# A change to a kernel

A Trainium2 kernel in raw Bass. Each change is traced through the code before it is run; then its result is given, and at the end why.

## The inputs

From the reference program:

~~~python
kernel_name = 'mk_seq_preln_d1_jaxref_r8_3473b1'
~~~

The reference program's inputs, by name, type and shape:

~~~text
L0_attn_tokens: float32 [16, 256, 128]
L0_attn_Wqg: float32 [128, 1280]
L0_attn_Wkv: float32 [128, 1280]
L0_attn_Wout: float32 [1024, 128]
L0_ffn_gate_kernel: float32 [128, 16]
L0_ffn_gate_bias: float32 [16]
L0_ffn_w_gate: float32 [16, 128, 64]
L0_ffn_w_up: float32 [16, 128, 64]
L0_ffn_w_down: float32 [16, 64, 128]
L0_ffn_sw_gate: float32 [128, 128]
L0_ffn_sw_up: float32 [128, 128]
L0_ffn_sw_down: float32 [128, 128]
~~~

## The kernel

This version passes the check below. Parts that the changes do not touch are left out, as marked.

~~~python
import math
from contextlib import ExitStack
import concourse.bass as bass
from concourse import mybir
F32 = mybir.dt.float32
F32R = mybir.dt.float32r
I32 = mybir.dt.int32
ALU = mybir.AluOpType
ACT = mybir.ActivationFunctionType
AX = mybir.AxisListType
P = 128
EPS_LN = 1e-5
INV_EPS = 1e12
MIN_NORM2 = 1e-24
RSQRT_MAGIC = 1597463007.0
SCALE = 2.5
SENTINEL = -2.0e38
def kernel_body(nc, tokens, Wqg, Wkv, Wout, gate_kernel, gate_bias,
                               w_gate, w_up, w_down, sw_gate, sw_up, sw_down, out):
    B, N, D = tokens.shape
    E, _, M = w_gate.shape
    T = N // P
    DV = 64
    H = Wout.shape[0] // DV
    DK = Wqg.shape[1] // H - DV
    NP = H // 2
    EC = E // 2
    FC = EC + 1
    NG = 4
    EG = E // NG
    TOP_K = 4
    HK = H * DK
    HV = H * DV
    SLOTS = NP
    assert D == P and T == 2 and DK == 16 and 2 * M == P and 2 * DV == P and H == E == 16 and FC == 9
    SKIP = ("-", "skip", 0)
    FILL = [
# ... lines 38 to 46 left out
    ENDS = {
# ... lines 48 to 53 left out
            [("L", "xT", 0), ("P", "qs", 2), ("P", "ks", 1)], [("P", "qs", 3), ("P", "ks", 2)], [("P", "g", 0)], [], [],
        ],
        0: [
            [], [("P", "qk", 0), ("P", "qk", 1), ("A", "g", 1)], [("P", "v", 0), ("A", "g", 2), ("P", "v", 1)],
            [("P", "v", 2), ("A", "g", 3)], [("P", "v", 3), ("N", "ones", 0), ("L", "xT", 0)],
            [("N", "nT", 0), ("L", "qk", 0), ("L", "qk", 1)], [("P", "g", 0), ("L", "v", 0), ("P", "g", 1)],
            [("L", "v", 1), ("L", "v", 2), SKIP],
        ],
        1: [
            [("A", "g", 2), ("P", "v", 3), ("N", "ones", 0)], [("N", "nT", 0), ("A", "g", 3)], [("F", "gu", 0), ("P", "g", 0), ("P", "g", 1)],
            [("O", "rT", 0), ("P", "g", 2), ("O", "rB", 0), ("O", "rB", 1)],
            [("L", "xT", 0), ("P", "g", 3), ("O", "rB", 2), ("O", "rB", 3)], [("L", "qk", 0), ("O", "y", 0), ("O", "y", 1)], [("L", "qk", 1), ("L", "v", 0)],
            [("L", "v", 1), ("O", "x2T", 0), ("L", "v", 2)],
        ],
        2: [[("F", "lg", 0), ("P", "v", 3), ("N", "ones", 0)], [("N", "nT", 0), ("P", "g", 0)]] + FILL[2:-1] + [FILL[-1] + [SKIP, SKIP]],
        B - 1: [
            [("F", "lg", 0), ("N", "ones", 0)], [("N", "nT", 0), ("D", "y2", 0), ("D", "y2", 1)],
            [("F", "gu", 0), ("F", "gu", 1), ("F", "gu", 2)], [("O", "rT", 0), ("F", "gu", 3), ("O", "rB", 0), ("O", "rB", 1)],
            [("F", "cD", 0), ("F", "gu", 4), ("F", "gu", 5), ("O", "rB", 2), ("O", "rB", 3)], [("O", "y", 0), ("O", "y", 1)],
            [("F", "gu", 6), ("F", "gu", 7)], [("F", "gu", 8), ("O", "x2T", 0), SKIP],
        ],
        B: [
            [("F", "lg", 0), ("N", "ones", 0), ("F", "gu", 0), ("N", "nT", 0), ("D", "y2", 0), ("F", "gu", 1), ("F", "gu", 2),
             ("D", "y2", 1), ("F", "gu", 3), ("F", "gu", 4), ("O", "rT", 0), ("F", "gu", 5), ("O", "rB", 0), ("O", "rB", 1),
             ("F", "gu", 6), ("F", "cT", 0), ("O", "rB", 2), ("O", "rB", 3), ("F", "gu", 7), ("F", "cB", 0), ("O", "y", 0),
             ("F", "cB", 1), ("F", "cB", 2), ("O", "y", 1), ("F", "cB", 3), ("F", "gu", 8), ("F", "y2", 0), ("F", "y2", 1),
             ("O", "x2T", 0), SKIP, SKIP, SKIP],
        ] + [[]] * (SLOTS - 1),
        B + 1: [
            [("F", "lg", 0), ("F", "gu", 0), ("F", "gu", 1), ("F", "gu", 2), ("F", "gu", 3), ("F", "gu", 4), ("F", "gu", 5),
             ("F", "gu", 6), ("F", "cT", 0), ("F", "w2", 0), ("F", "gu", 7), ("F", "cB", 0), ("F", "cB", 1), ("F", "gu", 8),
# ... lines 85 to 88 left out
    def fill(s):
        return ENDS.get(s, FILL)
    def order(s):
        return [job for slot in fill(s) for job in slot]
    assert all(len(plan) == SLOTS and sum(len(slot) for slot in plan) % 4 == 0 for plan in (FILL, *ENDS.values()))
    OFFSET = {"L": 2, "P": 1, "N": 1, "A": 0, "O": -1, "F": -2, "D": -3}
    JOBS = {"xT": 1, "qk": 2, "qs": NP // 2, "kf": 1, "ks": NP // 2 - 1, "v": 4, "g": 4, "ones": 1, "nT": 1, "rT": 1, "rB": 4, "y": 2,
            "x2T": 1, "lg": 1, "gu": FC, "cD": 1, "cT": 1, "cB": 4, "y2": 2}
    BY_DMA = B - 2
    def chunk(b, j):
        return (j - 1) % FC if b == B - 1 else j
    def gated_by_pool(b, j):
        return b == B - 2 or (b == B - 1 and j < 5)
    def gated_so_far(b, j):
        return FC * (b - B + 2) + j + 1
    def nth(kind, b):
        return b - BY_DMA if kind in ("cT", "cB") else b
    def stages(s):
        on = {k for k, d in OFFSET.items() if k != "N" and 0 <= s + d < B}
        return on | {"N"} if on & {"P", "O"} else on
    FIRST_STEP, LAST_STEP = -2, B + 2
    with ExitStack() as ctx:
        def sb(name, shape, dt=F32):
            return ctx.enter_context(nc.sbuf_tensor(name, shape, dt))
        def sem(name):
            return ctx.enter_context(nc.semaphore(name))
# ... lines 115 to 140 left out
        qk_rows = [nc.dram_tensor(f"qk_rows{q}", [2 * 2 * NP * 2 * DK, N], F32, kind="Internal").ap() for q in range(2)]
# ... lines 142 to 150 left out
        c_rows = nc.dram_tensor("c_rows", [2, NP * N], F32, kind="Internal").ap()
# ... lines 152 to 156 left out
        it = sb("it", [P, FC, N])
# ... lines 158 to 162 left out
        def activations(b):
            return it_other if b == B - 2 else it
# ... lines 165 to 170 left out
        NS = T * H
# ... lines 172 to 180 left out
        EB = E + 8
# ... lines 182 to 185 left out
        ps_s = [ctx.enter_context(nc.psum_tensor(f"ps_s{k}", [P, 512], F32)) for k in range(2)]
        ps_a = ctx.enter_context(nc.psum_tensor("ps_a", [P, 512], F32))
        ps_d = ctx.enter_context(nc.psum_tensor("ps_d", [P, 512], F32))
        ps_f = [ctx.enter_context(nc.psum_tensor(f"ps_f{k}", [P, 512], F32)) for k in range(4)]
        def scratch(at, shape):
            n = math.prod(shape)
            flat = ps_d[:, at:at + n]
            if len(shape) == 1:
                return flat
            names = "abc"[:len(shape)]
            return flat.rearrange(f"p ({' '.join(names)}) -> p {' '.join(names)}", **dict(zip(names[1:], shape[1:])))
# ... lines 197 to 205 left out
        def place_banks(s):
            bank.clear()
            for n, job in enumerate(order(s)):
                bank[job] = bank[job[1:]] = ps_f[n % 4]
        x_loaded, x_back = ([sem(f"{name}{q}") for q in range(2)] for name in ("x_loaded", "x_back"))
        w_loaded = [sem(f"w_loaded{k}") for k in range(4)]
        c_loaded = sem("c_loaded")
        out_stored = sem("out_stored")
        consts_pool, consts_dve = sem("consts_pool"), sem("consts_dve")
        w_hi, w_lo = sem("w_hi"), sem("w_lo")
        done = {k: sem(f"{k}_done") for k in JOBS}
        read = {k: sem(f"{k}_read") for k in JOBS}
        scores_done, values_done = sem("scores_done"), sem("values_done")
        relu_done, probs_done = sem("relu_done"), sem("probs_done")
        a2_done, aw_done = sem("a2_done"), sem("aw_done")
        ln1_ready, xh_ready, rstd1_ready, rstd2_ready = sem("ln1_ready"), sem("xh_ready"), sem("rstd1_ready"), sem("rstd2_ready")
        qk_squared = sem("qk_squared")
        high_copied, qk_first, qk_second = sem("high_copied"), sem("qk_first"), sem("qk_second")
        qk_stored, qk_loaded = [sem(f"qk_stored{q}") for q in range(2)], [sem(f"qk_loaded{q}") for q in range(2)]
        sums_done, vs_ready, v_normed = sem("sums_done"), sem("vs_ready"), sem("v_normed")
        gate_ready = sem("gate_ready")
        n_ready, tanh_n, r_ready = sem("n_ready"), sem("tanh_n"), sem("r_ready")
        ln2_ready, x2t_ready, x2h_ready = sem("ln2_ready"), sem("x2t_ready"), sem("x2h_ready")
        silu_done, c_ready = sem("silu_done"), sem("c_ready")
        c_stored, c_spread, it_scaled, ch_t = sem("c_stored"), sem("c_spread"), sem("it_scaled"), sem("ch_t")
        pool_gated = sem("pool_gated")
        ch_l, ch_p, ch_o, ch_n, ch_f = (sem(f"ch_{k}") for k in "lponf")
        ch_norms = sem("ch_norms")
        rstd_copied = sem("rstd_copied")
        block = ctx.enter_context(nc.Block())
        def run_flat(step):
            for s in range(FIRST_STEP, LAST_STEP + 1):
                place_banks(s)
                step(s, s % 2, stages(s), s)
        def wait(eng, semaphore, value):
            if not isinstance(value, int) or value > 0:
                eng.wait_ge(semaphore, value)
        def broadcast(ap, shape, at):
            return ap.unsqueeze(at).broadcast_to(shape)
        QK_LOADS, HALF_LOADS = 12 * 16, 16 * 16
        def stores(b):
            return (b + 1) // 2
        def whole_loads(b):
            return b // 2
        def low_parts_alone(b):
            return b in (1, 2)
        def squares_at(j):
            return sq[:, (j % 2) * 512:(j % 2 + 1) * 512]
        @block.sync
        def _(sp):
            def load_x(b, q):
                sp.dma_start(x_in[q][:], tokens[b].rearrange("(t p) d -> p t d", p=P)).then_inc(x_loaded[q], 16)
            load_x(0, 0)
            sp.dma_start(big[:, 0:HK + HV], Wqg).then_inc(w_loaded[0], 16)
            sp.dma_start(big[:, HK + HV:2 * (HK + HV)], Wkv).then_inc(w_loaded[3], 16)
# ... lines 261 to 266 left out
            def load_experts():
                base = 0
                for k, w, sw in ((1, w_gate, sw_gate), (2, w_up, sw_up)):
                    sp.dma_start(raw_experts[:, base:base + E * M].rearrange("p (e m) -> p e m", m=M),
                                 w.rearrange("e h m -> h e m")).then_inc(w_loaded[k], 16)
                    sp.dma_start(raw_experts[:, base + E * M:base + FC * P], sw).then_inc(w_loaded[k], 16)
                    base += FC * P
            def load_half(half, ready):
                rows = qk_rows[1].rearrange("(l a k e d) n -> l a e d k n", l=2, a=2, e=2, d=DK)
                for e in range(2):
                    for slot in range(4):
                        at = 64 * e + DK * slot
                        for a, l in enumerate((slot // 2, slot % 2)):
                            sp.dma_start(qkt[1][at:at + DK, a, NG * half:NG * half + NG, :].bitcast(F32),
                                         rows[l, a, e][:, NG * half:NG * half + NG, :]).then_inc(ready, 16)
            def store_qk(b, q):
                wait(sp, qk_loaded[q], whole_loads(b - 2) * QK_LOADS)
                if b == 3:
                    sp.wait_ge(qk_first, HALF_LOADS)
                    sp.wait_ge(qk_second, HALF_LOADS)
                rows = qk_rows[q].rearrange("(l p) n -> p l n", p=P)
                sp.dma_start(rows, qk_parts[:].rearrange("p l a c n -> p (l a c) n").bitcast(F32))\
                  .then_inc(qk_stored[q], 16)
            def load_qk(q):
                rows = qk_rows[q].rearrange("(l a k e d) n -> l a e d k n", l=2, a=2, e=2, d=DK)
                both = qk_rows[q].rearrange("(l m e d) n -> l e d m n", l=2, e=2, d=DK)
                for e in range(2):
                    for slot in range(4):
                        at = 64 * e + DK * slot
                        dst = qkt[q][at:at + DK, :, :, :].bitcast(F32)
                        lq, lk = slot // 2, slot % 2
                        if lq == lk:
                            sp.dma_start(dst.rearrange("p a k n -> p (a k) n"), both[lq, e]).then_inc(qk_loaded[q], 16)
                        else:
                            sp.dma_start(dst[:, 0], rows[lq, 0, e]).then_inc(qk_loaded[q], 16)
                            sp.dma_start(dst[:, 1], rows[lk, 1, e]).then_inc(qk_loaded[q], 16)
            def spread_combine(b):
                sp.wait_ge(read["cD"], b + 1)
                wait(sp, c_spread, 32 * b)
                sp.dma_start(c_rows.rearrange("e (c n) -> (e c) n", n=N), ctr[:]).then_inc(c_stored, 16)
                sp.wait_ge(c_stored, 16 * b + 16)
                wait(sp, it_scaled, 4 * b)
                for e in range(2):
                    sp.dma_start(cb[64 * e:64 * e + 64, :, :].rearrange("p c n -> p (c n)"),
                                 c_rows[e:e + 1, :].broadcast_to([64, NP * N])).then_inc(c_spread, 16)
            def step(s, q, on, at):
                if "D" in on:
                    sp.wait_ge(read["y2"], (s - 2) * 2)
                    sp.dma_start(out[s - 3].rearrange("(t p) d -> p t d", p=P), o_sb[:])\
                      .then_inc(out_stored, 16)
                if "A" in on:
                    wait(sp, read["y"], 2 * (s - 1))
                    sp.dma_start(x_res[q][:], tokens[s].rearrange("(t p) d -> p t d", p=P)).then_inc(x_back[q], 16)
                if "F" in on and at < B:
                    spread_combine(s - 2)
                if "L" in on:
                    b = s + 2
                    if b + 2 < B:
                        sp.wait_ge(ln1_ready, b + 1)
                        load_x(b + 2, q)
                    if b > 0:
                        sp.wait_ge(read["qk"], 2 * b + 2)
                        store_qk(b, q)
                        sp.wait_ge(qk_stored[q], stores(b) * 16)
                        wait(sp, scores_done, 16 * (b - 1))
                        if b == 1:
                            load_half(0, qk_first)
                            load_half(1, qk_second)
                            load_experts()
                        else:
                            load_qk(q)
            for s in range(FIRST_STEP, LAST_STEP + 1):
                step(s, s % 2, stages(s), s)
            sp.wait_ge(out_stored, 16 * B)
        @block.gpsimd
        def _(pool):
            n = [0]
            def built(ins):
                n[0] += 1
                ins.then_inc(consts_pool, 1)
                pool.wait_ge(consts_pool, n[0])
            built(pool.memset(minus_half[:], -0.5))
            built(pool.memset(ident[:], 0.0))
            built(pool.affine_select(out=ident[:], in_=ident[:], compare_op=ALU.not_equal, fill=1.0, base=0,
                                     pattern=[[-1, P]], channel_multiplier=1))
            built(pool.memset(qkt[1][:, 0].bitcast(F32), 0.0))
# ... lines 353 to 371 left out
            def select_table():
                built(pool.memset(selraw, 0.0))
                for row in (0, H, 64, 64 + H):
                    view = selraw.rearrange("k c (e m) -> k c e m", e=2)
                    built(pool.affine_select(out=view, in_=view, compare_op=ALU.not_equal, fill=1.0, base=-row,
                                             pattern=[[-2, NP], [-1, 2], [0, DV]], channel_multiplier=1))
            def square(s, h):
                wait(pool, values_done, 8 * s + (h - 4) // 2 + 1)
                pool.wait_ge(relu_done, 16 * s + h + 1)
                pool.tensor_tensor(p[h % 4][:], r[h % 2][:], r[h % 2][:], ALU.mult).then_inc(probs_done, 1)
            def root(dst, src, ready):
                pool.tensor_tensor(dst[:], src[:], minus_half[:].broadcast_to([P, T]), ALU.pow).then_inc(ready, 1)
            def gate_up_copies(b):
                for j in range(FC):
                    if gated_by_pool(b, j):
                        part = activations(b)[:, chunk(b, j), :]
                        pool.wait_ge(read["gu"], FC * b + j + 1)
                        pool.tensor_tensor(part, part, cb[:, j % NP, :], ALU.mult).then_inc(pool_gated, 1)
            def scale_values(b, half, ts):
                pool.wait_ge(vs_ready, b + 1)
                pool.wait_ge(read["v"], 4 * b + 4)
                for t in ts:
                    view = v[b % 3][:, t, half * 512:(half + 1) * 512].rearrange("p (h d) -> p h d", d=DV)
                    scale = vs[:, t, half * NP:(half + 1) * NP]
                    pool.tensor_tensor(view, view, broadcast(scale, [P, NP, DV], 2), ALU.mult).then_inc(v_normed, 1)
            def step(s, q, on, at):
                if at in (B, B + 1):
                    gate_up_copies(s - 2)
                for k in range(SLOTS):
                    if "A" in on:
                        for h in (2 * k, 2 * k + 1):
                            if (at, k) != (0, 0):
                                square(s, h)
                    if k == (0 if at < 0 else 1) and "L" in on:
                        pool.wait_ge(ch_l, 3 * (s + 3))
                        root(rstd1, var1, rstd1_ready)
                    if (at, k) == (-2, 1):
                        tables()
                    if (at, k) == (-1, 1):
                        select_table()
                        square(0, 0)
                        square(0, 1)
                    if "P" in on and k == (7 if at == 0 else 4):
                        scale_values(s + 1, 0, (0, 1))
                    if "A" in on and k in (0, 1):
                        scale_values(s, 1, (k,))
                    if k == 6 and "O" in on:
                        pool.wait_ge(ch_n, 3 * s)
                        root(rstd2, var2, rstd2_ready)
                    if "F" in on and at < B and k in (6, 7):
                        b = s - 2
                        for j in ((0,), (1, 2, 3))[k - 6]:
                            pool.wait_ge(read["gu"], FC * b + 2 * j + 2)
                            pool.wait_ge(c_spread, 32 * b + 32)
                            part = it[:, 2 * j:2 * j + 2, :]
                            pool.tensor_tensor(part, part, cb[:, 2 * j:2 * j + 2, :], ALU.mult).then_inc(it_scaled, 1)
            run_flat(step)
        @block.tensor
        def _(pe):
            pe.wait_ge(consts_dve, 1)
            weights = {"qk": 2, "v": 3, "g": 4, "lg": 5, "y": 5, "y2": 5, "gu": 7}
            BUSY = {(-2, "xT", 0): 18, (-2, "qk", 0): 7, (-2, "qk", 1): 2, (-2, "v", 0): 5}
            def keep_busy(n):
                for _ in range(n):
                    pe.matmul(ps_s[0][:, 0:N], rt[:, 0:P], rt[:], start=True, stop=True)
            def three(dst, stat, mov):
                pe.matmul(dst, stat[0], mov[0], start=True, stop=False)
                pe.matmul(dst, stat[0], mov[1], start=False, stop=False)
                return pe.matmul(dst, stat[1], mov[0], start=False, stop=True)
            def product(dst, stat, mov, start, stop, apart):
                if not apart:
                    return pe.matmul(dst, stat, mov, start=start, stop=stop)
                for half in (slice(0, 64), slice(64, 128)):
                    last = pe.matmul(dst[half], stat[:, half], mov, start=start, stop=stop)
                return last
            def filler(stage, kind, j, s, q, on, at):
# ... lines 448 to 527 left out
                elif kind == "y":
                    for c in range(NP):
                        if b < B - 1 and c % 4 == 0:
                            pe.wait_ge(read["rB"], 4 * b + c // 2 + 2)
                        if b == B - 1 and j == 0 and c % 2 == 0:
                            pe.wait_ge(read["rB"], 4 * b + c // 2 + 1)
                        last = product(ps[:, 0:D], heads3[b % 3][:, c, tok[j]], wout[:, c, :], c == 0, c == NP - 1, apart)
                elif kind == "x2T":
# ... lines 536 to 542 left out
                elif kind == "gu":
                    if j == 0:
                        pe.wait_ge(read["x2T"], b + 1)
                    cols = slice(chunk(b, j) * P, (chunk(b, j) + 1) * P)
                    three(ps[:, 0:N], (weg[0][:, cols], weg[1][:, cols]), (x2h[:], x2l[:]))
                    last = three(ps[:, N:2 * N], (weu[0][:, cols], weu[1][:, cols]), (x2h[:], x2l[:]))
                else:
                    for c in range(FC):
                        if b < BY_DMA:
                            if c < EC and c % 2 == 0:
                                pe.wait_ge(it_scaled, 4 * b + c // 2 + 1)
                            if c == EC:
                                pe.wait_ge(read["gu"], FC * b + FC)
                        elif c == EC:
                            pe.wait_ge(pool_gated, gated_so_far(b, FC - 1 if b == B - 2 else 0))
# ... lines 558 to 561 left out
            def last_rows(i):
                for c in ([EC], [0, 1], [2, 3], [4, 5], [6, 7])[i]:
                    if c == EC:
                        pe.wait_ge(relu_done, 16 * B)
                        pe.wait_ge(pool_gated, gated_so_far(B - 1, 0))
                    elif c % 2 == 0:
                        pe.wait_ge(read["cB"], 4 * nth("cB", B - 1) + c // 2 + 1)
                    for t in range(T):
                        last = pe.matmul(ps_s[t][:, 0:D], it[:, c, t * P:(t + 1) * P], wdown[:, c, :],
                                         start=(c == EC), stop=(c == EC - 1))
                        if c == EC - 1:
                            last.then_inc(done["y2"], 1)
            def wait_for_bank(n, s, at):
                m, d = n - 4, 0
                while True:
                    if m < 0:
                        d -= 1
                        m += len(order(at + d))
                    stage, kind, j = order(at + d)[m]
                    if stage in stages(at + d) and kind != "w2":
                        break
                    if at + d < FIRST_STEP:
                        return
                    m -= 4
                wait(pe, read[kind], nth(kind, s + d + OFFSET[stage]) * JOBS[kind] + j + 1)
            def scores(b, q, k):
                if b == 0 and k % 2 == 0:
                    pe.wait_ge(read["qs"], k // 2 + 1)
                    pe.wait_ge(read["kf" if k == 0 else "ks"], max(1, k // 2))
                elif b == 1 and k % NG == 0:
                    pe.wait_ge(qk_first if k == 0 else qk_second, HALF_LOADS)
                elif b > 1 and k == 0:
                    pe.wait_ge(qk_loaded[q], whole_loads(b) * QK_LOADS)
                for t in range(T):
                    for e in range(2):
                        if t == 0:
                            wait(pe, relu_done, 16 * b + 2 * k + e - 1)
                        rows = slice(64 * e, 64 * e + 64)
                        last = pe.matmul(ps_s[e][:, t * N:(t + 1) * N],
                                         qkt[q][rows, 1, k, t * P:(t + 1) * P], qkt[q][rows, 0, k, :],
                                         start=True, stop=True)
                        if t == T - 1:
                            last.then_inc(scores_done, 1)
            def step(s, q, on, at):
                if at == FIRST_STEP + 1:
                    pe.wait_ge(consts_pool, 14)
                if at == 1:
                    pe.wait_ge(consts_dve, 3)
                n = 0
                for k in range(SLOTS):
                    for stage, kind, j in fill(at)[k]:
                        if kind == "w2":
                            last_rows(j)
                        elif stage in on:
                            keep_busy(BUSY.get((at, kind, j), 0))
                            if (at, kind) == (FIRST_STEP, "xT"):
                                pe.wait_ge(consts_pool, 3)
                            wait_for_bank(n, s, at)
                            filler(stage, kind, j, s, q, on, at)
                        n += 1
                    if (at, k) == (-1, 0):
                        scores(0, 0, 0)
                    if k < SLOTS - 1:
                        if "A" in on:
                            scores(s, q, k + 1)
                    elif "A" in stages(at + 1) and at >= 0:
                        scores(s + 1, 1 - q, 0)
                    if "A" in on:
                        wait(pe, aw_done, 8 * s + k)
                        if k in (0, 4):
                            pe.wait_ge(v_normed, 4 * s + (2 if k == 0 else 4))
                        for t in range(T):
                            for e in range(2):
                                h = 2 * k + e
                                if t == 0:
                                    pe.wait_ge(probs_done, 16 * s + h + 1)
                                last = pe.matmul(ps_a[64 * e:64 * e + 64, 0:N],
                                                 v[s % 3][:, t, h * DV:(h + 1) * DV], p[h % 4][:, t * N:(t + 1) * N],
                                                 start=(t == 0), stop=(t == T - 1))
                        last.then_inc(values_done, 1)
            run_flat(step)
        @block.scalar
        def _(act):
# ... lines 645 to 649 left out
            def heads(w, c):
                return w.rearrange("p (h c) -> p h c", c=c)
            act.activation(heads(wqk[0][:, 0:HK], DK), gq[:, :, 0:DK], ACT.Copy).then_inc(w_hi, 1)
            def key_value_weights():
                act.wait_ge(w_loaded[3], 16)
                act.activation(heads(wqk[0][:, HK:2 * HK], DK), kv[:, :, 0:DK], ACT.Copy).then_inc(w_hi, 1)
                act.activation(heads(wv[0][:], DV), kv[:, :, DK:], ACT.Copy).then_inc(w_hi, 1)
            def gate_weights():
                act.activation(heads(wg[0][:], DV), gq[:, :, DK:], ACT.Copy).then_inc(w_hi, 1)
            def expert_weights():
                act.wait_ge(w_loaded[1], 32)
                act.activation(weg[0][:], raw_experts[:, 0:FC * P], ACT.Copy).then_inc(w_hi, 1)
                act.wait_ge(w_loaded[2], 32)
                act.activation(weu[0][:], raw_experts[:, FC * P:2 * FC * P], ACT.Copy).then_inc(w_hi, 1)
            def rectify(s, k):
                for h in (2 * k, 2 * k + 1):
                    wait(act, probs_done, 16 * s + h - 1)
                    act.wait_ge(scores_done, 16 * s + h + 1)
                    act.activation(r[h % 2][:], ps_s[h % 2][:], ACT.Relu).then_inc(relu_done, 1)
            def gates(stage, j, s):
                b = s + OFFSET[stage]
                dst = heads3[b % 3][:, 2 * j:2 * j + 2, :]
                act.wait_ge(read["g"], 4 * b + j + 1)
                act.activation(dst, dst, ACT.Tanh).then_inc(gate_ready, 1)
            def evacuate(stage, kind, j, s, q):
                b = s + OFFSET[stage]
# ... lines 676 to 678 left out
                if kind == "xT":
                    wait(act, done["g"], 4 * (b - 1))
                    act.wait_ge(done[kind], count)
                    act.activation(xh[b % 2][:], ps[:, 0:N], ACT.Copy).then_inc(xh_ready, 1)
                elif kind == "qk":
                    whole = ps[:].rearrange("p (c n) -> p c n", n=N)
                    if not low_parts_alone(b):
                        wait(act, qk_stored[1 - b % 2], stores(b - 1) * 16)
                        act.wait_ge(done[kind], count)
                        act.activation(qk_parts[:, 0, j, :, :], whole, ACT.Copy)
                    act.wait_ge(done[kind], count)
                    wait(act, done["ones"], b)
                    act.activation(qk_sq[:, j, :, :], whole, ACT.Square).then_inc(qk_squared, 1)
                elif kind in ("qs", "ks"):
# ... lines 693 to 695 left out
                elif kind == "v":
                    if j == 0:
                        wait(act, values_done, 8 * (b - 2))
                    act.wait_ge(done[kind], count)
                    act.activation(v[b % 3][:, j // 2, (j % 2) * 512:(j % 2 + 1) * 512], ps[:], ACT.Copy)
                    wait(act, sums_done, 4 * b + j - 1)
                    act.activation(squares_at(j), ps[:], ACT.Square).then_inc(read[kind], 1)
                elif kind == "g":
                    if j == 0:
                        wait(act, done["y"], 2 * (b - 2))
                    act.wait_ge(done[kind], count)
                    dst = heads3[b % 3][:, 2 * j:2 * j + 2, :]
                    act.activation(dst, ps[:].rearrange("p (c n) -> p c n", n=N), ACT.Silu).then_inc(read[kind], 1)
                elif kind == "ones":
                    act.wait_ge(done[kind], count)
                    act.activation(n2row[:], ps[:, 0:N], ACT.Copy).then_inc(read[kind], 1)
                elif kind in ("rT", "cT"):
                    spread, uses = (rt, "rB") if kind == "rT" else (ct, "cB")
                    wait(act, done[uses], 4 * nth(uses, b))
                    act.wait_ge(done[kind], count)
                    rows = slice(0, (6 if kind == "rT" else 2) * H)
                    act.activation(spread[rows, :], ps[rows, 0:N], ACT.Copy).then_inc(read[kind], 1)
                elif kind == "cD":
                    wait(act, c_stored, 16 * b)
                    act.wait_ge(done[kind], count)
                    act.activation(ctr[:], ps[0:E, 0:N], ACT.Copy).then_inc(read[kind], 1)
                elif kind == "x2T":
                    wait(act, done["gu"], FC * b)
                    act.wait_ge(done[kind], count)
                    act.activation(x2t, ps[:, 0:N], ACT.Copy).then_inc(x2t_ready, 1)
# ... lines 726 to 729 left out
                elif kind == "gu":
                    if j == 0:
                        if b == B - 2:
                            wait(act, done["y"], 2 * b + 2)
                        else:
                            wait(act, done["y2"], 2 * min(b, B - 2))
                    act.wait_ge(done[kind], count)
                    act.activation(activations(b)[:, chunk(b, j), :], ps[:, 0:N], ACT.Silu).then_inc(silu_done, 1)
                    if gated_by_pool(b, j):
                        wait(act, pool_gated, gated_so_far(b, j) - NP)
                        act.activation(cb[:, j % NP, :], ps[:, N:2 * N], ACT.Copy).then_inc(read[kind], 1)
            def step(s, q, on, at):
                for k in range(SLOTS):
                    if "A" in on:
                        if (at, k) != (0, 0):
                            rectify(s, k)
                    if ("A" in on and k > 0) or ("O" in on and k == 0):
                        pair, b = (k - 1, s) if k > 0 else (NP - 1, s - 1)
                        if pair == 0:
                            if at == 0:
                                act.wait_ge(w_lo, 4)
                            else:
                                wait(act, done["ones"], s + 2)
                        act.wait_ge(values_done, 8 * b + pair + 1)
                        act.activation(a2[:, pair, :], ps_a[:, 0:N], ACT.Square).then_inc(a2_done, 1)
                    if at == 1 and k == 4:
                        expert_weights()
                    for stage, kind, j in fill(at)[k]:
                        if stage in on and kind != "w2":
                            evacuate(stage, kind, j, s, q)
                            if kind == "g" and stage == "A":
                                gates(stage, j, s)
                        if (kind, j) == ("xT", 0) and at == FIRST_STEP:
                            key_value_weights()
                        if (kind, j) == ("v", 3) and at == FIRST_STEP + 1:
                            rectify(0, 0)
                            gate_weights()
                        if (kind, j) == ("gu", 1 if at == B else 0) and "O" in on:
                            act.wait_ge(n_ready, s)
                            act.activation(nn[:], nn[:], ACT.Tanh).then_inc(tanh_n, 1)
                    for stage, kind, j in fill(at)[k - 1] if k > 0 else ():
                        if kind == "g" and stage in on and stage == "P":
                            gates(stage, j, s)
            run_flat(step)
        @block.vector
        def _(dve):
            class Chain:
                def __init__(self, semaphore, per, b):
                    self.semaphore, self.per, self.b, self.n = semaphore, per, b, 0
                def __call__(self, ins, apart=False):
                    self.n += 1
                    assert self.n <= self.per
                    ins.then_inc(self.semaphore, 1)
                    dve.wait_ge(self.semaphore, self.b * self.per + self.n)
                    if apart:
                        dve.memset(carrier[:], 0.0)
                def end(self):
                    assert self.n == self.per, self.n
            def seed(link):
                m, y = ss[:], roots
                link(dve.tensor_single_scalar(y.bitcast(I32), m.bitcast(I32), 1, ALU.logical_shift_right))
                link(dve.tensor_scalar(y.bitcast(I32), y.bitcast(I32), -1.0, RSQRT_MAGIC, ALU.mult, ALU.add))
            def newton(link):
                m, y, t = ss[:], roots, half_m[:]
                link(dve.tensor_tensor(t, m, y, ALU.mult))
                link(dve.scalar_tensor_tensor(out=t, in0=t, scalar=-0.5, in1=y, op0=ALU.mult, op1=ALU.mult))
                link(dve.scalar_tensor_tensor(out=y, in0=t, scalar=1.5, in1=y, op0=ALU.add, op1=ALU.mult))
            NORM_OPS, P_OPS, O_OPS, F_OPS = 11, 2, 4, 17
            def row_stats(link, x, st, mv, var):
                for t in range(T):
                    last = dve.bn_stats(st[:, t, :], x[:, t, :])
                link(last, apart=True)
                for t in range(T):
                    last = dve.bn_aggr(mv[:, t, :], st[:, t, :])
                link(last)
                link(dve.tensor_scalar(var[:], mv[:, :, 1], EPS_LN, None, ALU.add))
            copies = [0]
            def normed_rows(which, x, mv, rstd, dst, ready):
                seen = rstd_seen[which]
                copies[0] += 1
                dve.tensor_copy(seen, rstd[:]).then_inc(rstd_copied, 1)
                dve.wait_ge(rstd_copied, copies[0])
                for t in range(T):
                    last = dve.scalar_tensor_tensor(out=dst[:, t, :], in0=x[:, t, :], scalar=mv[:, t, 0:1],
                                                    in1=seen[:, t:t + 1].broadcast_to([P, D]),
                                                    op0=ALU.subtract, op1=ALU.mult)
                last.then_inc(ready, 1)
            n = [0]
            def built(ins):
                n[0] += 1
                ins.then_inc(consts_dve, 1)
                dve.wait_ge(consts_dve, n[0])
# ... lines 822 to 836 left out
            def rest(k, w, raw, c):
                dve.wait_ge(w_hi, k)
                lo, hi = w[1], w[0]
                if c:
                    lo, hi = lo.rearrange("p (h c) -> p h c", c=c), hi.rearrange("p (h c) -> p h c", c=c)
                dve.tensor_tensor(lo, raw, hi.bitcast(F32), ALU.subtract).then_inc(w_lo, 1)
            def select_table():
                dve.wait_ge(consts_pool, 19)
                built(dve.tensor_copy(sel[:], selraw))
            def expert_weights():
                rest(5, [w[:] for w in weg], raw_experts[:, 0:FC * P], 0)
                rest(6, [w[:] for w in weu], raw_experts[:, FC * P:2 * FC * P], 0)
            def route_bias():
                dve.wait_ge(c_loaded, 80)
                dve.tensor_scalar(bias_too, bias[:], 0.5, None, ALU.add).then_inc(w_lo, 1)
                dve.wait_ge(w_lo, 5)
            def first_keys():
                dve.wait_ge(done["kf"], 1)
                dve.tensor_copy(qkt[0][:, 1, 0:2, :], bank[("kf", 0)][:].rearrange("p (c n) -> p c n", n=N))                   .then_inc(read["kf"], 1)
            def low_parts(j, b, stage="L"):
                ps = bank[(stage, "qk", j)]
                if low_parts_alone(b):
                    if b == 1:
                        dve.wait_ge(done["qs"], NP // 2)
                        dve.wait_ge(done["ks"], NP // 2 - 1)
                    else:
                        dve.wait_ge(qk_stored[1], 16)
                    dve.wait_ge(qk_squared, 2 * b + j + 1)
                    dve.tensor_copy(qk_parts[:, 0, j, :, :], ps[:].rearrange("p (c n) -> p c n", n=N))\
                       .then_inc(high_copied, 1)
                    dve.wait_ge(high_copied, 2 * b - 2 + j + 1)
                dve.wait_ge(qk_squared, 2 * b + j + 1)
                dve.tensor_tensor(qk_parts[:, 1, j, :, :], ps[:].rearrange("p (c n) -> p c n", n=N),
                                  qk_parts[:, 0, j, :, :].bitcast(F32), ALU.subtract).then_inc(read["qk"], 1)
            def sums(j, b):
                t, half = divmod(j, 2)
                dve.wait_ge(read["v"], 4 * b + j + 1)
                dve.tensor_reduce(ssv[:, t, half * NP:(half + 1) * NP],
                                  squares_at(j).rearrange("p (h d) -> p h d", d=DV), AX.X, ALU.add)\
                   .then_inc(sums_done, 1)
            def head_sums(P_on, O_on, s):
                dve.wait_ge(done["nT"], s + 2)
                sums = bank[("nT", 0)][:, 0:T * 3 * H].rearrange("p (t h) -> p t h", t=T)
                if O_on:
                    last = dve.tensor_copy(n2.rearrange("p (t h) -> p t h", t=T), sums[:, :, 0:H])
                if P_on:
                    last = dve.tensor_scalar(ssqk[:], sums[:, :, H:3 * H], MIN_NORM2, None, ALU.max)
                last.then_inc(read["nT"], 1)
            def norms_start(link, P_on, O_on, s):
                if P_on:
                    dve.wait_ge(sums_done, 4 * s + 8)
                dve.wait_ge(read["nT"], s + 2)
                seed(link)
            def head_norms(link, b, c):
                c = c[:].rearrange("p t h -> p (t h)")
                link(dve.tensor_tensor(n_too, n2, rn2, ALU.mult))
                dve.tensor_tensor(nn[:], n_too, c, ALU.mult).then_inc(n_ready, 1)
                link(dve.scalar_tensor_tensor(out=bound, in0=c, scalar=INV_EPS, in1=rn2, op0=ALU.mult, op1=ALU.min))
                dve.wait_ge(n_ready, b + 1)
            def query_key_norms(link, c):
                dve.reciprocal(c[:], ssqk[:, :, 0:H])
                link(dve.reciprocal(rk2[:], ssqk[:, :, H:2 * H]))
            def value_scales(link, b, c):
                link(dve.tensor_scalar(rnv, rnv, INV_EPS, None, ALU.min))
                if b > 0:
                    query_key_norms(link, c)
                wait(dve, v_normed, 4 * b)
                dve.tensor_tensor(vs[:], rnv, rk2[:], ALU.mult).then_inc(vs_ready, 1)
            def head_scales(link, b):
                dve.wait_ge(tanh_n, b + 1)
                link(dve.tensor_tensor(scales, nn[:].rearrange("p (t h) -> p t h", t=T),
                                       bound.rearrange("p (t h) -> p t h", t=T), ALU.mult))
                both = broadcast(scales, [P, T, 2, H], 2)
                link(dve.tensor_copy(rs[:, :, 0::4, :].bitcast(F32R), both))
                dve.tensor_tensor(rs[:, :, 1::4, :], both, rs[:, :, 0::4, :], ALU.subtract).then_inc(r_ready, 1)
            def split(link, dst, src, ready):
                hi = dst[:, :, 0, :]
                link(dve.tensor_copy(hi.bitcast(F32R), src))
                dve.tensor_tensor(dst[:, :, 1, :], src, hi, ALU.subtract).then_inc(ready, 1)
# ... lines 916 to 969 left out
            def step(s, q, on, at):
                pq = 1 - q
                O, F = "O" in on, "F" in on
# ... lines 973 to 977 left out
                def gate_up(cs):
                    for c in cs:
                        dve.wait_ge(silu_done, FC * fb + c + 1)
                        part = activations(fb)[:, chunk(fb, c), :]
                        dve.tensor_tensor(part, bank[("gu", c)][:, N:2 * N], part, ALU.mult).then_inc(read["gu"], 1)
                def scale_heads(js):
                    for j in js:
                        dve.wait_ge(done["rB"], 4 * b + j // 2 * 2 + 2)
                        dve.wait_ge(aw_done, 8 * b + 8)
                        part = heads3[b % 3][:, 2 * j:2 * j + 2, :]
                        dve.tensor_tensor(part, bank[("rB", j)][:].rearrange("p (c n) -> p c n", n=N), part, ALU.mult)\
                           .then_inc(read["rB"], 1)
                def scale_hidden(js):
                    for j in js:
                        if fb == B - 1 and j > 1:
                            dve.wait_ge(read["gu"], FC * fb + 2 * j + 3)
                        else:
                            dve.wait_ge(pool_gated, gated_so_far(fb, 2 * j + (2 if fb == B - 1 else 1)))
                        dve.wait_ge(done["cB"], 4 * nth("cB", fb) + j + 1)
                        part = activations(fb)[:, 2 * j:2 * j + 2, :]
                        dve.tensor_tensor(part, bank[("cB", j)][:].rearrange("p (c n) -> p c n", n=N), part,
                                          ALU.mult).then_inc(read["cB"], 1)
                def output_rows(ts=(0, 1), stage="D"):
                    db = s + OFFSET[stage]
                    wait(dve, out_stored, 16 * db)
                    for t in ts:
                        ps = ps_s[t] if db == B - 1 else bank[(stage, "y2", t)]
                        dve.wait_ge(done["y2"], 2 * db + t + 1)
                        dve.tensor_tensor(o_sb[:, t, :], ps[:, 0:D], x1[db % 2][:, t, :], ALU.add).then_inc(read["y2"], 1)
# ... lines 1007 to 1015 left out
                def gated_heads(k):
                    if ("A" in on and k > 0) or (O and k == 0):
                        pair, ab = (k - 1, s) if k > 0 else (NP - 1, b)
                        dve.wait_ge(a2_done, 8 * ab + pair + 1)
                        dve.wait_ge(gate_ready, 4 * ab + pair // 2 + 1)
                        part = heads3[ab % 3][:, pair, :]
                        dve.tensor_tensor(part, ps_a[:, 0:N], part, ALU.mult).then_inc(aw_done, 1)
                def head_norm_roots():
                    norms_start(link_norms, P_on, O, s)
                    newton(link_norms)
                    if 2 < at < B:
                        gated_heads(1)
                    newton(link_norms)
                    newton(link_norms)
                def residual_row(t):
                    dve.wait_ge(done["y"], 2 * b + t + 1)
                    dve.tensor_tensor(x1[pq][:, t, :], bank[("y", t)][:, 0:D], x_res[pq][:, t, :], ALU.add)\
                       .then_inc(read["y"], 1)
                def second_norm():
                    wait(dve, done["lg"], b)
                    dve.wait_ge(rstd2_ready, b + 1)
                    normed_rows(2, x1[pq], mv2, rstd2, xn2, ln2_ready)
                def low_rows():
                    dve.wait_ge(x2h_ready, b + 1)
                    dve.tensor_tensor(x2l[:], bank[("x2T", 0)][:, 0:N], x2h[:].bitcast(F32), ALU.subtract)\
                       .then_inc(read["x2T"], 1)
                def last_heads():
                    gated_heads(0)
# ... lines 1044 to 1071 left out
                def last_experts():
                    route_scores(link_f, fb)
                    route_groups(link_f)
                    route_experts(link_f, fb)
                    link_f.end()
                    gate_up([5, 6])
                    scale_hidden([0])
                    gate_up([7])
                    scale_hidden([1])
                    gate_up([8])
                    scale_hidden([2, 3])
                    output_rows(stage="F")
                def low_x():
                    dve.wait_ge(xh_ready, s + 3)
                    dve.tensor_tensor(xl[q][:], bank[("xT", 0)][:, 0:N], xh[q][:].bitcast(F32), ALU.subtract)\
                       .then_inc(read["xT"], 1)
                def row_norms():
                    wait(dve, done["xT"], s + 2)
                    dve.wait_ge(rstd1_ready, s + 3)
                    normed_rows(1, x_in[q], mv1, rstd1, xn, ln1_ready)
                def later_rows(link):
                    dve.wait_ge(x_loaded[1 - q], 16)
                    row_stats(link, x_in[1 - q], st1, mv1, var1)
                    link.end()
# ... lines 1096 to 1154 left out
                def later_stats():
                    dve.wait_ge(x_loaded[q], (s + 2 - q) * 8 + 16)
                    row_stats(link_l, x_in[q], st1, mv1, var1)
                    link_l.end()
                    route_bias()
# ... lines 1160 to 1171 left out
                for k in range(SLOTS):
# ... lines 1173 to 1220 left out
                        if O:
                            scale_heads([0, 1])
                        gated_heads(k)
                        if F:
                            gate_up([4, 5] if at == B - 1 else [5])
                        if L_on:
                            low_x()
                    if k == 5:
                        if O:
                            scale_heads([2, 3])
                        gated_heads(k)
                        if at == 1:
                            expert_weights()
                        if at == 1:
                            low_parts(0, s + 2)
                        if F and at < B - 1:
                            gate_up([6])
                        if O:
                            dve.wait_ge(x_back[pq], (b - pq) * 8 + 16)
                            residual_row(0)
                            residual_row(1)
                            dve.wait_ge(read["y"], 2 * b + 2)
                            row_stats(link_n, x1[pq], st2, mv2, var2)
                            link_n.end()
                    if k == 6:
                        gated_heads(k)
                        if at == B - 1:
                            gate_up([6])
                        if L_on and at > 1:
                            low_parts(0, s + 2)
                        if L_on:
                            low_parts(1, s + 2)
                        if L_on:
                            sums(0, s + 2)
                        if O:
                            second_norm()
                        if F:
                            gate_up([7])
                    if k == 7:
                        gated_heads(k)
                        if F:
                            gate_up([8])
# ... lines 1263 to 1267 left out
_INS = ["L0_attn_tokens", "L0_attn_Wqg", "L0_attn_Wkv", "L0_attn_Wout", "L0_ffn_gate_kernel", "L0_ffn_gate_bias",
        "L0_ffn_w_gate", "L0_ffn_w_up", "L0_ffn_w_down", "L0_ffn_sw_gate", "L0_ffn_sw_up", "L0_ffn_sw_down"]
def kernel(**inputs):
# ... lines 1271 to 1275 left out
    for name in _INS:
        a = np.ascontiguousarray(inputs[name])
        arrays[f"in_{name}"] = a
        args.append(nc.dram_tensor(f"in_{name}", a.shape, mybir.dt.from_np(a.dtype), kind="ExternalInput").ap())
    shape = inputs["L0_attn_tokens"].shape
    args.append(nc.dram_tensor("out_0", shape, F32, kind="ExternalOutput").ap())
# ... lines 1282 to 1285 left out
~~~

## The check

Each version is built for the chip and then run in the instruction-level simulator with its race detector on. The run must end, and the outputs must be finite and agree with the reference within bounds. A version can fail by a data race, a semaphore race, a deadlock, NaN or inf, wrong values, a read of memory that it has not written, or a refusal by the build. The simulator fills memory that was never written with NaN and refuses most reads of bytes that still belong to an earlier tile.

## Change 1, to the kernel above

~~~diff
--- before.py
+++ after.py
@@ -66,6 +66,8 @@
             [("L", "v", 1), ("O", "x2T", 0), ("L", "v", 2)],
         ],
         2: [[("F", "lg", 0), ("P", "v", 3), ("N", "ones", 0)], [("N", "nT", 0), ("P", "g", 0)]] + FILL[2:-1] + [FILL[-1] + [SKIP, SKIP]],
+        B - 2: FILL[:4] + [[("F", "gu", 5), ("P", "g", 3), ("O", "rB", 2), ("O", "rB", 3)], FILL[5], [("F", "gu", 6), ("F", "gu", 7)],
+                           [("F", "gu", 8), ("O", "x2T", 0), SKIP, SKIP, SKIP, SKIP]],
         B - 1: [
             [("F", "lg", 0), ("N", "ones", 0)], [("N", "nT", 0), ("D", "y2", 0), ("D", "y2", 1)],
             [("F", "gu", 0), ("F", "gu", 1), ("F", "gu", 2)], [("O", "rT", 0), ("F", "gu", 3), ("O", "rB", 0), ("O", "rB", 1)],
@@ -221,7 +223,7 @@
         ln1_ready, xh_ready, rstd1_ready, rstd2_ready = sem("ln1_ready"), sem("xh_ready"), sem("rstd1_ready"), sem("rstd2_ready")
         qk_squared = sem("qk_squared")
         high_copied, qk_first, qk_second = sem("high_copied"), sem("qk_first"), sem("qk_second")
-        qk_stored, qk_loaded = [sem(f"qk_stored{q}") for q in range(2)], [sem(f"qk_loaded{q}") for q in range(2)]
+        qk_stored, qk_loaded = [sem(f"qk_stored{q}") for q in range(2)], [[sem(f"qk_loaded{q}{g}") for g in range(2)] for q in range(2)]
         sums_done, vs_ready, v_normed = sem("sums_done"), sem("vs_ready"), sem("v_normed")
         gate_ready = sem("gate_ready")
         n_ready, tanh_n, r_ready = sem("n_ready"), sem("tanh_n"), sem("r_ready")
@@ -242,7 +244,7 @@
                 eng.wait_ge(semaphore, value)
         def broadcast(ap, shape, at):
             return ap.unsqueeze(at).broadcast_to(shape)
-        QK_LOADS, HALF_LOADS = 12 * 16, 16 * 16
+        QK_LOADS, HALF_LOADS = 6 * 16, 16 * 16
         def stores(b):
             return (b + 1) // 2
         def whole_loads(b):
@@ -280,14 +282,22 @@
                             sp.dma_start(qkt[1][at:at + DK, a, NG * half:NG * half + NG, :].bitcast(F32),
                                          rows[l, a, e][:, NG * half:NG * half + NG, :]).then_inc(ready, 16)
             def store_qk(b, q):
-                wait(sp, qk_loaded[q], whole_loads(b - 2) * QK_LOADS)
+                for g in range(2):
+                    wait(sp, qk_loaded[q][g], whole_loads(b - 2) * QK_LOADS)
                 if b == 3:
                     sp.wait_ge(qk_first, HALF_LOADS)
                     sp.wait_ge(qk_second, HALF_LOADS)
                 rows = qk_rows[q].rearrange("(l p) n -> p l n", p=P)
                 sp.dma_start(rows, qk_parts[:].rearrange("p l a c n -> p (l a c) n").bitcast(F32))\
                   .then_inc(qk_stored[q], 16)
-            def load_qk(q):
+            def load_qk(b, q):
+                begun = [0]
+                def loaded(dma):
+                    dma.then_inc(qk_loaded[q][begun[0] // 2 % 2], 16)
+                    begun[0] += 1
+                    turn = begun[0] // 2
+                    if begun[0] % 2 == 0 and 2 <= turn < 6:
+                        sp.wait_ge(qk_loaded[q][turn % 2], (whole_loads(b) - 1) * QK_LOADS + 32 * (turn // 2))
                 rows = qk_rows[q].rearrange("(l a k e d) n -> l a e d k n", l=2, a=2, e=2, d=DK)
                 both = qk_rows[q].rearrange("(l m e d) n -> l e d m n", l=2, e=2, d=DK)
                 for e in range(2):
@@ -296,10 +306,10 @@
                         dst = qkt[q][at:at + DK, :, :, :].bitcast(F32)
                         lq, lk = slot // 2, slot % 2
                         if lq == lk:
-                            sp.dma_start(dst.rearrange("p a k n -> p (a k) n"), both[lq, e]).then_inc(qk_loaded[q], 16)
+                            loaded(sp.dma_start(dst.rearrange("p a k n -> p (a k) n"), both[lq, e]))
                         else:
-                            sp.dma_start(dst[:, 0], rows[lq, 0, e]).then_inc(qk_loaded[q], 16)
-                            sp.dma_start(dst[:, 1], rows[lk, 1, e]).then_inc(qk_loaded[q], 16)
+                            loaded(sp.dma_start(dst[:, 0], rows[lq, 0, e]))
+                            loaded(sp.dma_start(dst[:, 1], rows[lk, 1, e]))
             def spread_combine(b):
                 sp.wait_ge(read["cD"], b + 1)
                 wait(sp, c_spread, 32 * b)
@@ -334,7 +344,7 @@
                             load_half(1, qk_second)
                             load_experts()
                         else:
-                            load_qk(q)
+                            load_qk(b, q)
             for s in range(FIRST_STEP, LAST_STEP + 1):
                 step(s, s % 2, stages(s), s)
             sp.wait_ge(out_stored, 16 * B)
@@ -591,7 +601,8 @@
                 elif b == 1 and k % NG == 0:
                     pe.wait_ge(qk_first if k == 0 else qk_second, HALF_LOADS)
                 elif b > 1 and k == 0:
-                    pe.wait_ge(qk_loaded[q], whole_loads(b) * QK_LOADS)
+                    for g in range(2):
+                        pe.wait_ge(qk_loaded[q][g], whole_loads(b) * QK_LOADS)
                 for t in range(T):
                     for e in range(2):
                         if t == 0:
@@ -1233,7 +1244,7 @@
                             expert_weights()
                         if at == 1:
                             low_parts(0, s + 2)
-                        if F and at < B - 1:
+                        if F and at < B - 2:
                             gate_up([6])
                         if O:
                             dve.wait_ge(x_back[pq], (b - pq) * 8 + 16)
@@ -1244,7 +1255,7 @@
                             link_n.end()
                     if k == 6:
                         gated_heads(k)
-                        if at == B - 1:
+                        if at >= B - 2:
                             gate_up([6])
                         if L_on and at > 1:
                             low_parts(0, s + 2)
~~~

### Trace

1. The hunks in order.
 - (a) `ENDS` gains a `B - 2` plan, built from `FILL[:4]`, a written slot 4, `FILL[5]` and written slots 6 and 7. It touches job order and the banks `ps_f[n % 4]`.
 - (b) `qk_loaded[q]` becomes a pair of semaphores per `q`.
 - (c) `QK_LOADS` goes from 192 to 96.
 - (d) `store_qk` waits on both semaphores of the pair.
 - (e) `load_qk(b, q)` alternates the semaphores and gains SP waits between pairs of DMAs.
 - (f) Its three `dma_start` calls go through `loaded`.
 - (g) The call becomes `load_qk(b, q)`.
 - (h) `scores` waits on both semaphores.
 - (i) The Vector engine's `gate_up([6])` at k 5 is limited to `at < B - 2`, and at k 6 it runs for `at >= B - 2`.

2. Count for (e). Per `e`, slot 0 has lq = lk = 0 and gives one DMA, slots 1 and 2 give two each, and slot 3 gives one. That makes 6, and 12 for both values of `e`. The index `begun // 2 % 2` sends DMAs 0,1 / 4,5 / 8,9 to g 0 and 2,3 / 6,7 / 10,11 to g 1. Each semaphore gets 6 × 16 = 96 per load, which is the new `QK_LOADS`.

3. Inner waits for b = 2, q = 0, with base (1 − 1) × 96 = 0. After 2 DMAs turn is 1, and no wait follows. After 4, turn is 2: wait g 0 ≥ 32. After 6, turn is 3: g 1 ≥ 32. After 8, turn is 4: g 0 ≥ 64. After 10, turn is 5: g 1 ≥ 64. After 12, turn is 6 and the test excludes it. Can another increment meet a threshold? At the wait g 0 ≥ 32 only DMAs 0 and 1 have been issued on g 0, so 32 is the sum of everything outstanding. At g 0 ≥ 64 only DMAs 0, 1, 4 and 5 have been issued. The Trainium skill's DMA page warns that with two DMAs sharing a semaphore, an intermediate value does not say which landed. Every threshold here is the full total, so the warning is met.

4. Do two successive loads on one `q` mix? For b = 4, `store_qk(4, 0)` first waits both semaphores at `whole_loads(2) * 96` = 96, which is all of load b = 2. The base for b = 4 is (2 − 1) × 96 = 96, the first wait is 128, and the last inner waits are 160. For b = 3, q = 1, `whole_loads(3)` is 1 and the base is 0. Batch 1 used `load_half` with `qk_first` and `qk_second`, which never touch `qk_loaded`, so 0 is right. For b = 5 the wait is `whole_loads(3) * 96` = 96 and the base is 96. `store_qk(2)` and `store_qk(3)` pass 0, which `wait` drops. The counts agree across batches.

5. Consumer (h). For b = 2 the tensor engine waits g 0 ≥ 96 and g 1 ≥ 96, all 12 transfers. For b = 4 it waits 192 on each. Batch 5 goes to q = 1, so nothing ahead of it adds to these. Overwriting `qkt[q]` stays behind `wait(sp, scores_done, 16 * (b - 1))`. Can the new SP waits deadlock? Each depends only on DMAs that SP has already issued, and these need nothing further from an engine. No cycle arises. Semaphores grow by two; the printed declarations come to well under 256.

6. Plan (a): which stages are on at step B − 2? L is batch B and is off. P is B − 1, A is B − 2, O is B − 3, F is B − 4, D is B − 5, and N is on with P and O. So no L job is needed. Slot 4 lists gu 5, P g 3, rB 2 and rB 3; slot 6 lists gu 6 and gu 7; slot 7 lists gu 8 and x2T. Does the plan contain lg, cD and gu 0 to 4, and y 0, y 1 once each, with gu 6 not repeated? These would lie in `FILL[:4]` and `FILL[5]`, which are left out, as is the number of jobs the `% 4` assertion sums. Not guessed at. The printed consumers agree with this split: k 4 takes only [5] in ordinary steps, so gu 4 lies earlier; P g 3 remains in slot 4, and the scalar loop over `fill(at)[k - 1]` runs its `gates` at k 5.

7. Order of gu 6. PE and ScalarE both follow `fill(at)`. At B − 2 the Vector engine does [5] at k 4, nothing for gu at k 5, then [6] and [7] at k 6, [8] at k 7. This is ascending, as `silu_done` ≥ FC·fb + c + 1 and the increments of `read["gu"]` require. With the k 5 test at `B - 2` and the k 6 test from `B - 2`, step B − 2 runs gu 6 exactly once; B − 3 keeps it at k 5 and B − 1 at k 6.

8. Can the later gu 6 form a cycle? At k 5 the Vector engine reads rB 2 and 3, then y 0 and y 1. If y 0 and y 1 close slot 5, gu 6 reuses the bank of rB 2, gu 7 that of rB 3, gu 8 that of y 0, x2T that of y 1. All four are read at k 5, before the Vector engine reaches its gu 6 at k 6. x2T comes last and needs `second_norm`, also at k 6 and before gu 7; PE issues gu 7 and gu 8 without it. Pool at k 6 does `root(rstd2...)` from the k 5 chain, before its own gu waits; its largest one, j = 3, needs FC·b + 8, i.e. gu 7 read at k 6. No circle.

9. Banks into step B − 1. The plan ends gu 6, gu 7, gu 8, x2T and four SKIPs. lg at n = 0 meets a SKIP, whose stage is not on, and goes four further back to gu 6. ones meets gu 7, nT meets gu 8, and y2 0 meets x2T. Each `wait_for_bank` names a `read` count of the real previous user, so reuse is guarded. Does y2 0 waiting for `read["x2T"]` block? `low_rows` supplies it from `x2h_ready`; its call site is left out. x2T itself needs no y2 of step B − 1, so no printed line closes a loop.

10. The test `at >= B - 2` lacks `F`. Could gu 6 run at B, B + 1 or B + 2? At B + 2, fb = B and `silu_done` would never reach FC·B + 7. At B + 1, `last_experts` already takes [5, 6], [7] and [8], and the loop's `if F: gate_up([8])` at k 7 would repeat gu 8 there, so the loop cannot run at B + 1. At B, Pool gates all chunks of B − 2 and the loop's `if F: gate_up([7])` would also double-count, so the loop cannot run there either. For B + 2, the lines before `for k in range(SLOTS)` are left out; output for B − 1 is already written by `output_rows(stage="F")`, so that step has no vector work left. The printed lines show no path into the loop there.

11. Weighing. The semaphore split is exact, both consumers are updated, and the order of gu 6 agrees on all engines. The riskiest access is the tensor engine's read of `qkt[q]` after split loads, closed by both waits at `whole_loads(b) * QK_LOADS`. What remains open is the unseen `FILL` rows and the unguarded `at >= B - 2` at B + 2. The forecast is a pass.

Verdict before the run: it passes the check (chance of passing: 79 in 100).

### Result

The version passed the check. It also gave the right result on a Trainium2 chip.

## Why change 1 passed

A near version failed with a semaphore race:

~~~text
SemaphoreRace: SP (I-115) waits for semaphore $168 qk_loaded0 >= 16, which can be met by SP (I-111) (incremented it to 16) and also by SP (I-113) (incremented it to 48): on hardware the wait may pass after either.
~~~

From that version to this one:

~~~diff
--- before.py
+++ after.py
@@ -224,5 +224,5 @@
         qk_squared = sem("qk_squared")
         high_copied, qk_first, qk_second = sem("high_copied"), sem("qk_first"), sem("qk_second")
-        qk_stored, qk_loaded = [sem(f"qk_stored{q}") for q in range(2)], [sem(f"qk_loaded{q}") for q in range(2)]
+        qk_stored, qk_loaded = [sem(f"qk_stored{q}") for q in range(2)], [[sem(f"qk_loaded{q}{g}") for g in range(2)] for q in range(2)]
         sums_done, vs_ready, v_normed = sem("sums_done"), sem("vs_ready"), sem("v_normed")
         gate_ready = sem("gate_ready")
@@ -245,5 +245,5 @@
         def broadcast(ap, shape, at):
             return ap.unsqueeze(at).broadcast_to(shape)
-        QK_LOADS, HALF_LOADS = 12 * 16, 16 * 16
+        QK_LOADS, HALF_LOADS = 6 * 16, 16 * 16
         def stores(b):
             return (b + 1) // 2
@@ -283,5 +283,6 @@
                                          rows[l, a, e][:, NG * half:NG * half + NG, :]).then_inc(ready, 16)
             def store_qk(b, q):
-                wait(sp, qk_loaded[q], whole_loads(b - 2) * QK_LOADS)
+                for g in range(2):
+                    wait(sp, qk_loaded[q][g], whole_loads(b - 2) * QK_LOADS)
                 if b == 3:
                     sp.wait_ge(qk_first, HALF_LOADS)
@@ -290,12 +291,12 @@
                 sp.dma_start(rows, qk_parts[:].rearrange("p l a c n -> p (l a c) n").bitcast(F32))\
                   .then_inc(qk_stored[q], 16)
-            AT_ONCE = 3
             def load_qk(b, q):
                 begun = [0]
                 def loaded(dma):
-                    dma.then_inc(qk_loaded[q], 16)
+                    dma.then_inc(qk_loaded[q][begun[0] // 2 % 2], 16)
                     begun[0] += 1
-                    if AT_ONCE <= begun[0] < 12:
-                        sp.wait_ge(qk_loaded[q], (whole_loads(b) - 1) * QK_LOADS + 16 * (begun[0] - AT_ONCE + 1))
+                    turn = begun[0] // 2
+                    if begun[0] % 2 == 0 and 2 <= turn < 6:
+                        sp.wait_ge(qk_loaded[q][turn % 2], (whole_loads(b) - 1) * QK_LOADS + 32 * (turn // 2))
                 rows = qk_rows[q].rearrange("(l a k e d) n -> l a e d k n", l=2, a=2, e=2, d=DK)
                 both = qk_rows[q].rearrange("(l m e d) n -> l e d m n", l=2, e=2, d=DK)
@@ -601,5 +602,6 @@
                     pe.wait_ge(qk_first if k == 0 else qk_second, HALF_LOADS)
                 elif b > 1 and k == 0:
-                    pe.wait_ge(qk_loaded[q], whole_loads(b) * QK_LOADS)
+                    for g in range(2):
+                        pe.wait_ge(qk_loaded[q][g], whole_loads(b) * QK_LOADS)
                 for t in range(T):
                     for e in range(2):
~~~

The place most easily broken is the new throttle in `load_qk`: SP now waits in the middle of a run of twelve loads that still have others in flight.

The near version counted all twelve on the single `qk_loaded[q]`. With `AT_ONCE = 3`, after the third `dma_start` for batch 2 (base 0) it waited for 16 * (3 − 3 + 1) = 16 while 48 were outstanding. The message names this: `qk_loaded0 >= 16` can be met by I-111 (to 16) and by I-113 (to 48). The first and third loads are the likely pair.

The rule comes from the message and from the Trainium skill's DMA page: when DMAs in flight share a semaphore, a value below their total does not say which has landed.

Here `qk_loaded[q][begun[0] // 2 % 2]` alternates two semaphores by pairs of loads, and `32 * (turn // 2)` is the full total issued on the semaphore waited for. At g 0 ≥ 32 four loads have been issued, but only two on g 0. At g 0 ≥ 64 eight have been issued, four on g 0. The next load on that semaphore is issued only after the wait. Each gets 6 × 16 = 96 per batch, the new `QK_LOADS`, and `store_qk` and `scores` wait on both.

The trace in hindsight. The forecast was right. Step 3 decided it: "every threshold here is the full total" recounts correctly, as 32, 32, 64 and 64 above the base, with 2, 2, 4 and 4 loads issued on the semaphore concerned. Step 4 carries this to base 96 for batches 4 and 5.



Step 6 left the jobs of `FILL[:4]` and `FILL[5]` open, step 8 assumed that y 0 and y 1 close slot 5, step 9 lacked the call site of `low_rows`, and step 10 inferred that B + 2 does not reach `gate_up([6])`. The pass settles that none of these breaks this version in the simulator. The right result on the chip is a separate run. The near version on a chip is not run.

To carry over. When a stream of DMAs is throttled by waits in its middle, check at each wait that the threshold equals everything issued so far on that semaphore, apart from increments ordered after those that the wait counts. If more is outstanding on it without that order, the wait does not name which transfer finished.
